# A change to a kernel

A Trainium2 kernel in raw Bass. Each change is traced through the code before it is run; then its result is given, and at the end why.

## The inputs

The reference program's inputs, by name, type and shape:

~~~text
x: float32 [8, 100, 512]
ctx_1024: float32 [8, 722, 512]
L0_xattn_w_q: float32 [512, 512]
L0_xattn_w_k: float32 [512, 512]
L0_xattn_w_v: float32 [512, 512]
L0_xattn_w_o: float32 [512, 512]
L0_ffn_gate_w: float32 [8, 512]
L0_ffn_balance_bias: float32 [8]
L0_ffn_w1: float32 [8, 1024, 512]
L0_ffn_w2: float32 [8, 512, 1024]
L1_xattn_Wq: float32 [512, 512]
L1_xattn_bq: float32 [512]
L1_xattn_Wk: float32 [512, 512]
L1_xattn_bk: float32 [512]
L1_xattn_Wv: float32 [512, 512]
L1_xattn_bv: float32 [512]
L1_xattn_Wo: float32 [512, 512]
L1_xattn_bo: float32 [512]
L1_ffn_Wg: float32 [8, 512]
L1_ffn_ln_scale: float32 [8, 512]
L1_ffn_ln_bias: float32 [8, 512]
L1_ffn_W1: float32 [8, 512, 128]
L1_ffn_b1: float32 [8, 128]
L1_ffn_W2: float32 [8, 128, 512]
L1_ffn_b2: float32 [8, 512]
~~~

## The kernel

This version passes the check below. Parts that the changes do not touch are left out, as marked.

~~~python
from contextlib import ExitStack
import concourse.bass as bass
import numpy as np
from concourse import mybir
NB, TQ, D = 8, 100, 512
NT = NB * TQ
NK = 722
NH, DH = 16, 32
NE = 8
HID0 = 1024
HID1 = 128
P = 128
C = D // P
HALF_K = NK // 2
HALF_T = NT // 2
KT_TILES = -(-NK // P)
LAST_K = NK - (KT_TILES - 1) * P
HT = HID0 // P
W_SCALE = 256.0
# ... lines 20 to 27 left out
STEPS = NH + 2
# ... lines 29 to 44 left out
def build(nc, a):
# ... lines 46 to 50 left out
    with ctx:
        def sb(name, shape, dt=fp32):
            return ctx.enter_context(nc.sbuf_tensor(name, shape, dt))
        def sem(name):
            return ctx.enter_context(nc.semaphore(name))
# ... lines 56 to 60 left out
        QT = xTf[:, :, :].rearrange("p c t -> p (c t)").bitcast(fp16).rearrange(
            "p (s c t) -> p s c t", s=2, c=C)
        W = sb("W", [P, 4, 2, C, D], fp16)
        ident = sb("ident", [P, P])
        ident16 = sb("ident16", [P, P], fp16)
        eid = sb("eid", [P, 1, NE])
# ... lines 67 to 72 left out
        lnbT = sb("lnbT", [P, C, NE])
        b1T = sb("b1T", [P, NE])
        biasH = sb("biasH", [P, NE])
# ... lines 76 to 93 left out
        KT = part(C * NK, fp16).rearrange("p (s g n) -> p s g n", s=2, g=C)
        kst_at = at[0]
        Kst = part(NH * NK // 2, fp16).rearrange("p (h n) -> p h n", h=NH)
        V = [part(KT_TILES * NH * DH, fp16).rearrange("p (t h s d) -> p t h s d", t=KT_TILES, h=NH, s=2)
# ... lines 98 to 102 left out
        PT = [part(KT_TILES * P, fp16).rearrange("p (s t q) -> p s t q", s=2, t=KT_TILES) for _ in range(2)]
# ... lines 104 to 107 left out
        Wf = [[stage_at(kst_at), stage_at(kst_at + C * D), stage_at(qst_at), out_stage],
              [stage_at(0), stage_at(C * NK), stage_at(2 * C * NK), out_stage]]
# ... lines 110 to 112 left out
        w1 = part(C * HID0, fp16).rearrange("p (s c n) -> p s c n", s=2, c=C)
# ... lines 114 to 120 left out
        g_s = part(NB * NE).rearrange("p (b e) -> p b e", b=NB)
        g_m = part(NB * 8).rearrange("p (b e) -> p b e", b=NB)
        g_i = part(NB * 8, u32).rearrange("p (b e) -> p b e", b=NB)
        g_f = part(NB * 8).rearrange("p (b e) -> p b e", b=NB)
        g_1 = part(NB * NE).rearrange("p (b e) -> p b e", b=NB)
        g_2 = part(NB * NE).rearrange("p (b e) -> p b e", b=NB)
        g_c = part(NB * NE).rearrange("p (b e) -> p b e", b=NB)
        g_h = part(NB * NE, fp16).rearrange("p (s b e) -> p s b e", s=2, b=NB)
        g_n = part(NB)
        assert at[0] <= AREA
        wf1 = wf.rearrange("p (c n) -> p c n", c=C)
        wfe = wf.rearrange("p (c e n) -> p c e n", c=C, e=NE)
        w1e = w1[:, :, :, :].rearrange("p s c (e n) -> p s c e n", e=NE)
        Wflat = W[:, :, :, :, :].rearrange("p w s c n -> p (w s c n)")
        b2f = Wflat[:, 0:2 * D].bitcast(fp32)
        b2h = Wflat[:, 2 * D:4 * D].rearrange("p (s n) -> p s n", s=2)
        maskT = Wflat[:, 4 * D:4 * D + NT]
        biasF = tok[:, 0:2, :]
# ... lines 139 to 149 stand in the diff
        q_ps, q_hi, q_lo = sem("q_ps"), sem("q_hi"), sem("q_lo")
        qst_in = [sem(f"qst_in{k}") for k in range(2)]
        kst_in = [sem(f"kst_in{k}") for k in range(2)]
        ctx_in, ctx_begun, ctx_hi, ctx_split = sem("ctx_in"), sem("ctx_begun"), sem("ctx_hi"), sem("ctx_split")
        ctx0_hi = sem("ctx0_hi")
        proj_ps, proj_hi, proj_lo = sem("proj_ps"), sem("proj_hi"), sem("proj_lo")
        scores, maxed, probs = sem("scores"), sem("maxed"), sem("probs")
        probsT, pt_hi, pt_lo = sem("probsT"), sem("pt_hi"), sem("pt_lo")
        pv, norm_chain, attn_rows, attn_out = sem("pv"), sem("norm_chain"), sem("attn_rows"), sem("attn_out")
        o_ps, o_add = sem("o_ps"), sem("o_add")
        g_ps, g_pre, g_exp, g_chain, g_done = sem("g_ps"), sem("g_pre"), sem("g_exp"), sem("g_chain"), sem("g_done")
        comb_ps, comb_out = sem("comb_ps"), sem("comb_out")
        wf_in, fw_hi, fw_split = sem("wf_in"), sem("fw_hi"), sem("fw_split")
# ... lines 163 to 165 left out
        b2_in, b2_hi, b2_split = sem("b2_in"), sem("b2_hi"), sem("b2_split")
        mask_ps, mask_out = sem("mask_ps"), sem("mask_out")
        bh_ps, bh_out, w1m_hi = sem("bh_ps"), sem("bh_out"), sem("w1m_hi")
        out_written = sem("out_written")
        OT_AT = {2 * k: k for k in range(NB - 1)}
        PROD_AT = {2 * k + 1 + i: (k, i) for k in range(NB - 1) for i in range(2)}
        ADD_AT = {2 * k + 3: k for k in range(NB - 1)}
        MOMENTS_AT = {2 * k + 4: k for k in range(NB - 1)}
        APPLY_AT = {2 * k + 6: k for k in range(6)}
        LNT_AT = {2 * k + 7: k for k in range(6)}
# ... lines 176 to 187 stand in the diff
        block = ctx.enter_context(nc.Block())
        @block.sync
        def _(sp):
            def load_weights(layer, k):
                sp.dma_start(Wf[layer][k], a[("wk", "wv", "wq", "wo")[k] + str(layer)]).then_inc(w_in[k], 16)
# ... lines 193 to 197 left out
            def stack_q(b, par):
                for r in range(3):
                    for j in range(4):
                        src = QT[32 * j:32 * j + 32, r // 2, :, bass.ds(b * TQ, TQ)]
# ... lines 202 to 284 left out
        def _(pool):
            def split_ctx(gb, par):
# ... lines 287 to 289 left out
                pool.wait_ge(ctx_hi, gb)
                nc.gpsimd.tensor_tensor(ctxH[par][:, 1, :, :], ctxF[:, :, :], ctxH[par][:, 0, :, :], ALU.subtract)\
                    .then_inc(ctx_split, 1)
            def norm_root(n, b):
# ... lines 294 to 299 stand in the diff
                if layer == 1:
                    pool.wait_ge(h_ps, 2 * HT * NE)
                    split_ctx(g0, 0)
                for b in range(NB):
                    norm_root(2 * layer, b)
                split_ctx(g0 + 1, 1)
                with pool.Fori(0, 3) as i:
                    for par in range(2):
# ... lines 308 to 315 stand in the diff
            def bank(k, rows, cols):
                return psum[0:rows, k, 0:cols]
            def rows_transpose(k, b, done):
                for c in range(C):
                    last = nc.tensor.transpose(psum[:, k, c * TQ:(c + 1) * TQ],
                                               tok[0:TQ, b, c * P:(c + 1) * P], ident[0:TQ, 0:TQ])
                last.then_inc(done, 1)
            def three(out, lhs, rhs, first=True, last=True):
                n = len(lhs)
                for c in range(n):
                    (lh, ll), (rh, rl) = lhs[c], rhs[c]
                    for k, (l_, r_) in enumerate(((lh, rh), (lh, rl), (ll, rh))):
                        ins = mm(out, l_, r_, start=first and c == 0 and k == 0,
# ... lines 329 to 412 left out
            def output_transpose(layer, k):
                if 4 <= k < NB - 1:
                    pe.wait_ge(ts_lo, NB * (2 * layer + 1) + k - 3)
                elif k == NB - 1:
                    pe.wait_ge(ts_lo, NB * (2 * layer + 1) + 6)
                elif k == 0:
                    pe.wait_ge(proj_lo, NB * (layer + 1) * NU)
                else:
                    pe.wait_ge(ot_lo, NB * layer + k)
                if layer == 0:
                    pe.wait_ge(attn_rows, 2 * k + 2)
                else:
                    pe.wait_ge(attn_out, k + 1)
                rows_transpose(J_BANK, k, ot_ps)
            def output_product(layer, k, half):
                if k == 0 and half == 0:
                    pe.wait_ge(w_split, w_count(layer, 3, 3))
                if half == 0:
                    pe.wait_ge(ot_lo, NB * layer + k + 1)
                    if k > 0:
                        pe.wait_ge(o_add, NB * layer + k)
                cs = (2 * half, 2 * half + 1)
                ins = three(bank(J_BANK + 1, TQ, D), [xT_of(c, slice(k * TQ, (k + 1) * TQ)) for c in cs],
                            [(W[:, 3, 0, c, :], W[:, 3, 1, c, :]) for c in cs], first=half == 0, last=half == 1)
                if half == 1:
                    ins.then_inc(o_ps, 1)
            def norm_transpose(layer, k):
                if k <= 3:
                    pe.wait_ge(ot_lo, NB * layer + k + 4)
                else:
                    pe.wait_ge(ts_lo, NB * (2 * layer + 1) + k)
                if k >= 6:
                    pe.wait_ge(ot_lo, NB * layer + NB)
                pe.wait_ge(ln_out, NB * (2 * layer + 1) + k + 1)
                rows_transpose(J_BANK, k, ts_ps)
            def attend(layer, gb, par, more):
                pe.wait_ge(qst_in[par], (gb - par) * 96 + 192)
                for s in range(STEPS):
                    if s < NH:
                        score(gb, par, s)
                    if 1 <= s <= NH:
                        probs_transpose(gb, s - 1)
                    if s >= 2:
                        values(gb, par, s - 2)
                    if more:
                        for u, c in CHUNKS_AT[s]:
                            project(layer, gb + 1, 1 - par, u, c)
                    elif s in PROD_AT:
                        output_product(layer, *PROD_AT[s])
                    if not more and s in OT_AT:
# ... lines 463 to 507 stand in the diff
                pe.wait_ge(fw_split, 2 * xe + 1)
                for n in range(2 * HT):
                    half, j = n // HT, n % HT
                    if not (first and n < 4):
                        pe.wait_ge(h_act, xe * 2 * HT + n - 3)
                    if first and n == HT:
                        pe.wait_ge(ts_lo, NB * (2 * layer + 2))
                    cols = slice(j * P, (j + 1) * P)
                    three(bank(n % 4, P, HALF_T), [(w1[:, 0, c, cols], w1[:, 1, c, cols]) for c in range(C)],
                          [xT_of(c, slice(half * HALF_T, (half + 1) * HALF_T)) for c in range(C)]).then_inc(h_ps, 1)
                    for job in between.get(("h", n), []):
                        job()
                pe.wait_ge(fw_split, 2 * xe + 2)
                for u in range(2 * C):
                    half, m = u // C, u % C
                    if not (first and u < 4):
                        pe.wait_ge(y_mul, xe * 2 * C + u - 3)
                    out = bank(4 + u % 4, P, HALF_T)
                    cols = slice(half * HALF_T, (half + 1) * HALF_T)
                    if layer == 1:
                        for s in range(2):
                            mm(out, b2h[0:NE, s, m * P:(m + 1) * P], maskT[0:NE, cols], start=s == 0, stop=False)
                    for j in range(HT):
                        if m == 0:
                            pe.wait_ge(h_lo, xe * 2 * HT + half * HT + j + 1)
                        ins = three(out, [(w2[:, 0, j, m * P:(m + 1) * P], w2[:, 1, j, m * P:(m + 1) * P])],
                                    [tuple(hc[:, s, j, cols] for s in range(2))],
                                    first=j == 0 and layer == 0, last=j == HT - 1)
                    ins.then_inc(y_ps, 1)
                    for job in between.get(("y", u), []):
                        job()
# ... lines 539 to 550 left out
            for layer in range(2):
                g0 = layer * NB
# ... lines 553 to 571 left out
                units(range(8, NU))
                pe.wait_ge(pad_set, layer + 1)
                with pe.Fori(0, 3) as i:
                    for par in range(2):
# ... lines 576 to 607 stand in the diff
        @block.scalar
        def _(act):
            copy = ACT.Copy
            def weight_high(layer, k, c):
# ... lines 612 to 617 stand in the diff
                    act.wait_ge(lns_scaled, 1)
                nc.scalar.activation(w1e[:, 0, c, e, :], wfe[:, c, e, :], copy, scale=lnsT[:, c, e:e + 1])\
                    .then_inc(w1m_hi, 1)
            def norm_high(n, b, k, keep):
                act.wait_ge(ts_ps, NB * n + b + 1)
                src = psum[:, k, 0:C * TQ].rearrange("p (c t) -> p c t", c=C)
                if keep:
                    nc.scalar.activation(xTf[:, :, b * TQ:(b + 1) * TQ], src, copy)
                nc.scalar.activation(xT[:, 0, :, b * TQ:(b + 1) * TQ], src, copy).then_inc(ts_hi, 1)
            def output_high(layer, b):
                act.wait_ge(ot_ps, NB * layer + b + 1)
                nc.scalar.activation(xT[:, 0, :, b * TQ:(b + 1) * TQ],
                                     psum[:, J_BANK, 0:C * TQ].rearrange("p (c t) -> p c t", c=C), copy)\
                    .then_inc(ot_hi, 1)
# ... lines 632 to 638 left out
            def unit_high(gb, par, u, very_first=False):
                act.wait_ge(proj_ps, gb * NU + u + 1)
                k = J_BANK + u % 2
                if UNITS[u][0] == "K":
# ... lines 643 to 645 left out
                    out, src = KT[:, 0, g, half * HALF_K:(half + 1) * HALF_K], psum[:, k, 0:HALF_K]
                else:
                    t = UNITS[u][1]
                    r = key_rows(t)
                    out, src = V[par][0:r, t, :, 0, :], psum[0:r, k, :].rearrange("p (h d) -> p h d", h=NH)
# ... lines 651 to 657 left out
            def probsT_high(gb, h):
                if h >= 2:
                    act.wait_ge(pv, gb * NH + h - 1)
                for k in range(2):
                    act.wait_ge(probsT, 2 * (gb * NH + h) + k + 1)
                    nc.scalar.activation(PT[h % 2][:, 0, 3 * k:3 * k + 3, 0:TQ],
                                         psum[:, T_BANK + k, 0:3 * TQ].rearrange("p (t q) -> p t q", t=3), copy)\
                        .then_inc(pt_hi, 1)
            def attend(layer, b, gb, par, more):
                last_batch = not more
                for s in range(STEPS + 1):
# ... lines 669 to 704 stand in the diff
                    if not (first and n < 4):
                        act.wait_ge(h_lo, xe * 2 * HT + n - 3)
                    src = psum[:, n % 4, 0:HALF_T]
# ... lines 708 to 721 stand in the diff
                xe = NE
                def high(n):
                    half, j = n // HT, n % HT
                    act.wait_ge(h_mul, xe * 2 * HT + n + 1 - 2 * HT * NE)
                    nc.scalar.activation(hc[:, 0, j, half * HALF_T:(half + 1) * HALF_T], hp[n % 2], copy)\
                        .then_inc(h_hi, 1)
                def gelu(n):
                    j = n % HT
                    act.wait_ge(h_ps, xe * 2 * HT + n + 1)
                    if n >= 2:
                        act.wait_ge(h_mul, n - 1)
                    nc.scalar.activation(hs[n % 2], psum[:, n % 4, 0:HALF_T], ACT.Gelu, scale=UNSCALE,
# ... lines 734 to 750 stand in the diff
            for layer in range(2):
                g0 = layer * NB
                def units(us):
                    for u in us:
                        unit_high(g0, 0, u, very_first=layer == 0)
                if layer == 0:
                    act.wait_ge(ctx_in, 16)
                    for c in range(C):
                        nc.scalar.activation(ctxH[0][:, 0, c, :], ctxF[:, c, :], copy).then_inc(ctx0_hi, 1)
# ... lines 760 to 775 left out
                with act.Fori(0, 3) as i:
                    for par in range(2):
                        attend(layer, 0, g0 + 2 * i + par, par, True)
# ... lines 779 to 793 stand in the diff
            v = nc.vector
            def low(out, src, scale, high):
                return v.scalar_tensor_tensor(out, src, scale, high, ALU.mult, ALU.subtract)
            def weight_low(layer, k, c):
                dve.wait_ge(w_hi, w_count(layer, k, c))
                low(W[:, k, 1, c, :], Wf[layer][k][:, c, :], W_SCALE, W[:, k, 0, c, :]).then_inc(w_split, 1)
            def block_low(c, e):
                dve.wait_ge(w1m_hi, NE * c + e + 1)
                ins = low(w1e[:, 1, c, e, :], wfe[:, c, e, :], lnsT[:, c, e:e + 1], w1e[:, 0, c, e, :])
# ... lines 803 to 806 left out
            def norm_moments(n, b):
                dve.wait_ge(ln_st, NB * n + b + 1)
                v.bn_aggr(mv[0:TQ, b, :], bst[0:TQ, b, :]).then_inc(ln_ag, 1)
            def norm_variance(n, b):
                dve.wait_ge(ln_ag, NB * n + b + 1)
                v.tensor_scalar(ve[0:TQ, b:b + 1], mv[0:TQ, b, 1:2], LN_EPS, None, ALU.add).then_inc(ln_var, 1)
            def norm_apply(n, b):
                dve.wait_ge(ln_rs, NB * n + b + 1)
                v.tensor_scalar(tok[0:TQ, b, :], x[0:TQ, b, :], mv[0:TQ, b, 0:1], rstd[0:TQ, b:b + 1],
                                ALU.subtract, ALU.mult).then_inc(ln_out, 1)
            def norm_low(n, b, k):
                dve.wait_ge(ts_hi, NB * n + b + 1)
                cols = slice(b * TQ, (b + 1) * TQ)
                low(xT[:, 1, :, cols], psum[:, k, 0:C * TQ].rearrange("p (c t) -> p c t", c=C), 1.0,
                    xT[:, 0, :, cols]).then_inc(ts_lo, 1)
# ... lines 822 to 826 left out
            def output_add(layer, b):
                dve.wait_ge(o_ps, NB * layer + b + 1)
                if layer == 1:
                    dve.wait_ge(bo_add, NB)
                v.scalar_tensor_tensor(x[0:TQ, b, :], psum[0:TQ, J_BANK + 1, :], UNSCALE, x[0:TQ, b, :],
                                       ALU.mult, ALU.add).then_inc(o_add, 1)
                dve.wait_ge(o_add, NB * layer + b + 1)
                norm_stats(2 * layer + 1, b)
# ... lines 835 to 863 left out
            def normalise(layer, b, gb, par, half):
# ... lines 865 to 867 left out
                v.tensor_reduce(red[0:TQ, :, :], psum[0:TQ, O_BANK + half, :].rearrange("q (h s d) -> q h d s", h=8, s=2),
                                AX.X, ALU.add).then_inc(norm_chain, 1)
# ... lines 870 to 872 left out
                v.tensor_tensor(out, red[0:TQ, :, :], rrec[0:TQ, :].unsqueeze(2).broadcast_to([TQ, 8, DH]), ALU.mult)\
                    .then_inc(attn_rows, 1)
            def value_bias(b, gb):
# ... lines 876 to 882 stand in the diff
                        row_max(gb, s)
                    if 1 <= s <= NH:
                        probsT_low(gb, s - 1)
                    if more and s >= 1:
# ... lines 887 to 890 left out
                    if last_batch:
# ... lines 892 to 895 left out
                        if s in ADD_AT:
                            output_add(layer, ADD_AT[s])
                        if s in MOMENTS_AT:
                            norm_moments(2 * layer + 1, MOMENTS_AT[s])
# ... lines 900 to 923 stand in the diff
            logits = psum[0:TQ, O_BANK, 0:NB * NE].rearrange("q (b e) -> q b e", b=NB)
            def route_two():
                dve.wait_ge(g_exp, 1)
                v.tensor_scalar(g_1[0:TQ, :, :], g_e[0:TQ, :, :], 1.0, None, ALU.add).then_inc(g_chain, 1)
                dve.wait_ge(g_chain, 1)
                v.reciprocal(g_s[0:TQ, :, :], g_1[0:TQ, :, :]).then_inc(g_chain, 1)
                dve.wait_ge(g_chain, 2)
                find_top(2, g_s)
                v.tensor_tensor(g_1[0:TQ, :, :], expert_ids, g_f[0:TQ, :, 0:1].broadcast_to(full),
                                ALU.is_equal).then_inc(g_chain, 1)
# ... lines 934 to 937 left out
                v.tensor_tensor(g_c[0:TQ, :, :], g_1[0:TQ, :, :], g_2[0:TQ, :, :], ALU.add).then_inc(g_chain, 1)
                v.tensor_scalar(g_n[0:TQ, :], g_n[0:TQ, :], 1e-6, None, ALU.add).then_inc(g_chain, 1)
                dve.wait_ge(g_chain, 10)
                v.tensor_tensor(g_1[0:TQ, :, :], g_c[0:TQ, :, :], g_s[0:TQ, :, :], ALU.mult).then_inc(g_chain, 1)
                v.reciprocal(g_m[0:TQ, :, 0], g_n[0:TQ, :]).then_inc(g_chain, 1)
                dve.wait_ge(g_chain, 12)
                v.tensor_tensor(g_c[0:TQ, :, :], g_1[0:TQ, :, :], g_m[0:TQ, :, 0:1].broadcast_to(full),
                                ALU.mult).then_inc(g_chain, 1)
                dve.wait_ge(g_chain, 13)
                v.tensor_copy(g_h[0:TQ, 0, :, :], g_c[0:TQ, :, :]).then_inc(g_chain, 1)
# ... lines 948 to 962 stand in the diff
                dve.wait_ge(y_ps, xe * 2 * C + u + 1)
                gates = comb[:, bass.ds(xe, 1), half * HALF_T:(half + 1) * HALF_T].rearrange("p o t -> p (o t)")
                v.scalar_tensor_tensor(ytmp[u % 2], psum[:, 4 + u % 4, 0:HALF_T], UNSCALE, gates, ALU.mult, ALU.mult)\
                    .then_inc(y_mul, 1)
            def y_sum(xe, u):
                half, m = u // C, u % C
                cols = slice(half * HALF_T, (half + 1) * HALF_T)
                dve.wait_ge(y_mul, xe * 2 * C + u + 1)
                v.tensor_tensor(yT[:, m, cols], yT[:, m, cols], ytmp[u % 2], ALU.add).then_inc(y_add, 1)
# ... lines 972 to 977 left out
            def w1_low(xe, k):
                dve.wait_ge(fw_hi, 8 * xe + k + 1)
                ins = low(w1[:, 1, k, :], wf1[:, k, :], W_SCALE, w1[:, 0, k, :])
                if k == C - 1:
                    ins.then_inc(fw_split, 1)
            def w2_low(xe, k, done):
                dve.wait_ge(fw_hi, done)
                ins = low(w2[:, 1, 2 * k:2 * k + 2, :].rearrange("p j n -> p (j n)"),
                          wf[:, 2 * k * D:(2 * k + 2) * D], W_SCALE,
# ... lines 987 to 992 stand in the diff
                        w1_low(xe, k)
                        y_pieces(xe - 1, (2 * k, 2 * k + 1))
                for n in range(2 * HT):
                    half, j = n // HT, n % HT
# ... lines 997 to 1003 stand in the diff
                        v.tensor_tensor(g_e[0:TQ, :, :], logits, bal[0:TQ, :, :].broadcast_to(full), ALU.add)\
                            .then_inc(g_pre, 1)
                        v.memset(yT[:, :, :], 0.0).then_inc(y_add, 2)
                    if first and n == 4:
                        route_two()
                    if n >= 8 and n % 2 == 0:
                        k = n // 2 - 4
                        w2_low(xe, k, 8 * xe + 4 + k + 1)
            def expert1():
                def low_half(n):
                    half, j = n // HT, n % HT
# ... lines 1015 to 1032 stand in the diff
                low_half(2 * HT - 1)
            def x_update(layer, b):
                dve.wait_ge(yt_ps, NB * layer + b + 1)
                v.tensor_tensor(x[0:TQ, b, :], psum[0:TQ, T_BANK + b % 2, :], x[0:TQ, b, :], ALU.add)\
# ... lines 1037 to 1048 left out
            for layer in range(2):
                g0 = layer * NB
# ... lines 1051 to 1053 left out
                if layer == 0:
                    for c in range(C):
                        dve.wait_ge(ctx0_hi, c + 1)
                        ins = v.tensor_tensor(ctxH[0][:, 1, c, :], ctxF[:, c, :], ctxH[0][:, 0, c, :], ALU.subtract)
# ... lines 1058 to 1096 left out
                else:
                    dve.wait_ge(bo_in, 16)
                    for b in range(NB):
                        v.tensor_tensor(x[0:TQ, b, :], x[0:TQ, b, :], boB[0:TQ, :], ALU.add).then_inc(bo_add, 1)
                for k in range(2):
                    v.memset(Pr[k][0:TQ, NK:KT_TILES * P], 0.0)
                    ins = v.memset(PT[k][:, :, :, TQ:P], 0.0)
                ins.then_inc(pad_set, 1)
                for u in range(8, NU):
                    unit(u)
# ... lines 1107 to 1135 stand in the diff
                            half, m = u // C, u % C
                            dve.wait_ge(y_ps, 2 * C * NE + u + 1)
                            v.tensor_scalar(yT[:, m, half * HALF_T:(half + 1) * HALF_T], psum[:, 4 + u % 4, 0:HALF_T],
                                            UNSCALE, None, ALU.mult).then_inc(y_mul, 1)
# ... lines 1140 to 1181 left out
~~~

## The check

Each version is built for the chip and then run in the instruction-level simulator with its race detector on. The run must end, and the outputs must be finite and agree with the reference within bounds. A version can fail by a data race, a semaphore race, a deadlock, NaN or inf, wrong values, a read of memory that it has not written, or a refusal by the build. The simulator fills memory that was never written with NaN and refuses most reads of bytes that still belong to an earlier tile.

## Change 1, to the kernel above

~~~diff
--- before.py
+++ after.py
@@ -139,11 +139,13 @@
         biasHi = tok[:, 2, :].bitcast(fp16).rearrange("p (s n) -> p s n", s=2)
         psum = ctx.enter_context(nc.psum_tensor("psum", [P, 8, 512], fp32))
         S_BANK, T_BANK, O_BANK, J_BANK = 0, 2, 4, 6
+        hidden_bias = psum[:, O_BANK, NB * NE:NB * NE + NE]
+        SPREAD_BANKS = (O_BANK + 1, J_BANK + 1)
         x_in, ident_in, small_in, bias_in = sem("x_in"), sem("ident_in"), sem("small_in"), sem("bias_in")
         bo_in, bo_add, const_set, bias_split = sem("bo_in"), sem("bo_add"), sem("const_set"), sem("bias_split")
         pad_set, id16_set, lns_scaled = sem("pad_set"), sem("id16_set"), sem("lns_scaled")
         w_in = [sem(f"w_in{k}") for k in range(4)]
-        w_hi, w_split = sem("w_hi"), sem("w_split")
+        w_hi, w_split, w_scaled = sem("w_hi"), sem("w_split"), sem("w_scaled")
         ln_st, ln_ag, ln_var, ln_rs, ln_out = sem("ln_st"), sem("ln_ag"), sem("ln_var"), sem("ln_rs"), sem("ln_out")
         ts_ps, ts_hi, ts_lo = sem("ts_ps"), sem("ts_hi"), sem("ts_lo")
         ot_ps, ot_hi, ot_lo = sem("ot_ps"), sem("ot_hi"), sem("ot_lo")
@@ -176,12 +178,16 @@
         def weight_chunks_at(s, layer, b):
             if b == NB - 2 and 8 <= s < 12:
                 return [(layer, 3, s - 8)]
-            if b == NB - 1 and layer == 0 and 6 <= s < 12:
-                return [(1, n // 4, n % 4) for n in (2 * (s - 6), 2 * (s - 6) + 1)]
+            if b == NB - 1 and layer == 0 and 3 <= s < 9:
+                return [(1, n // 4, n % 4) for n in (2 * (s - 3), 2 * (s - 3) + 1)]
+            return []
+        def expert_chunks_at(s, layer, b):
+            if layer == 0 and b == NB - 1 and 12 <= s < 16:
+                return [s - 12]
             return []
         def expert_blocks_at(s, layer, b):
-            if layer == 1 and b == NB - 1 and 6 <= s < 14:
-                return [(n // NE, n % NE) for n in range(4 * (s - 6), 4 * (s - 5))]
+            if layer == 1 and b == NB - 1 and 3 <= s < 11:
+                return [(n // NE, n % NE) for n in range(4 * (s - 3), 4 * (s - 2))]
             return []
         def w_count(layer, k, c):
             return 16 * layer + 4 * k + c + 1
@@ -294,6 +300,15 @@
                 pool.wait_ge(ln_var, NB * n + b + 1)
                 nc.gpsimd.tensor_tensor(rstd[0:TQ, b:b + 1], ve[0:TQ, b:b + 1], mhalf[0:TQ, :], ALU.pow)\
                     .then_inc(ln_rs, 1)
+            def weight_low(n, layer, k, c):
+                pool.wait_ge(w_scaled, n + 1)
+                nc.gpsimd.tensor_tensor(W[:, k, 1, c, :], Wf[layer][k][:, c, :], W[:, k, 0, c, :], ALU.subtract)\
+                    .then_inc(w_split, 1)
+            def w1_low(k):
+                pool.wait_ge(w_scaled, 3 * C + k + 1)
+                ins = nc.gpsimd.tensor_tensor(w1[:, 1, k, :], wf1[:, k, :], w1[:, 0, k, :], ALU.subtract)
+                if k == C - 1:
+                    ins.then_inc(fw_split, 1)
             pool.wait_ge(const_set, 1)
             for layer in range(2):
                 g0 = layer * NB
@@ -308,8 +323,16 @@
                         gb = g0 + 2 * i + par
                         pool.wait_ge(proj_ps, (gb + 1) * NU)
                         split_ctx(gb + 2, par)
-                for b in range(NB):
-                    norm_root(2 * layer + 1, b)
+                n = 0
+                for s in range(STEPS):
+                    for chunk in weight_chunks_at(s, layer, NB - 1):
+                        weight_low(n, *chunk)
+                        n += 1
+                    for k in expert_chunks_at(s, layer, NB - 1):
+                        w1_low(k)
+                    if s in MOMENTS_AT:
+                        norm_root(2 * layer + 1, MOMENTS_AT[s])
+                norm_root(2 * layer + 1, NB - 1)
         @block.tensor
         def _(pe):
             mm = nc.tensor.matmul
@@ -463,45 +486,54 @@
                         output_transpose(layer, OT_AT[s])
                     if not more and s in LNT_AT:
                         norm_transpose(layer, LNT_AT[s])
+                    if not more and layer == 1 and 12 <= s < 16:
+                        hidden_biases(2 * (s - 12))
+                    if not more and s == 16:
+                        for b in range(NB // 2):
+                            gate(layer, b)
             def gate(layer, b):
                 if b == 0:
                     pe.wait_ge(small_in, 16 * 8)
+                    pe.wait_ge(attn_rows, 2 * NB * (layer + 1) - 1)
                 pe.wait_ge(ts_lo, NB * (2 * layer + 1) + b + 1)
                 for c in range(C):
                     last = mm(psum[0:TQ, O_BANK, b * NE:(b + 1) * NE], xTf[:, c, b * TQ:(b + 1) * TQ],
                               gateT[:, layer, c, :], start=c == 0, stop=c == C - 1)
-                if b == NB - 1:
+                if b == NB - 1 or layer == 1 and b == NB // 2 - 1:
                     last.then_inc(g_ps, 1)
-            def hidden_biases():
-                pe.wait_ge(wf_in, 16 * (2 * NE + 1))
+            def hidden_biases(e0):
+                if e0 == 0:
+                    pe.wait_ge(wf_in, 16 * (2 * NE + 1))
+                    pe.wait_ge(attn_rows, 4 * NB - 1)
+                for e in (e0, e0 + 1):
+                    for c in range(C):
+                        last = mm(hidden_bias[:, e:e + 1], wf1[:, c, e * P:(e + 1) * P],
+                                  lnbT[:, c, e:e + 1], start=c == 0, stop=c == C - 1)
+                if e0 == NE - 2:
+                    last.then_inc(bh_ps, 1)
+            def spread_gates(layer, half):
+                pe.wait_ge(g_done, 1 if layer == 0 else 2 + half)
+                pe.wait_ge(id16_set, 1)
+                if half == 0:
+                    pe.wait_ge(o_add, NB * (layer + 1))
+                splits = 2 if layer == 0 else 1
                 for e in range(NE):
-                    for c in range(C):
-                        last = mm(psum[:, O_BANK + 1, e:e + 1], wf1[:, c, e * P:(e + 1) * P],
-                                  lnbT[:, c, e:e + 1], start=c == 0, stop=c == C - 1)
-                last.then_inc(bh_ps, 1)
-            def spread_gates(layer):
-                pe.wait_ge(g_done, layer + 1)
-                pe.wait_ge(id16_set, 1)
-                pe.wait_ge(ts_lo, NB * (2 * layer + 2))
-                halves = 2 if layer == 0 else 1
-                for e in range(NE):
-                    for half in range(2):
-                        n = 2 * e + half
-                        if n >= 2:
-                            pe.wait_ge(comb_out, 16 * layer + n - 1)
-                        for k in range(4):
-                            b = 4 * half + k
-                            for s in range(halves):
-                                last = mm(psum[:, J_BANK + n % 2, k * TQ:(k + 1) * TQ],
-                                          g_h[0:TQ, s, b, e:e + 1].broadcast_to([TQ, P]), ident16[0:TQ, 0:TQ],
-                                          start=s == 0, stop=s == halves - 1)
-                        last.then_inc(comb_ps, 1)
+                    n = half * NE + e
+                    if n >= 2:
+                        pe.wait_ge(comb_out, 16 * layer + n - 1)
+                    for k in range(4):
+                        b = 4 * half + k
+                        for s in range(splits):
+                            last = mm(psum[:, SPREAD_BANKS[n % 2], k * TQ:(k + 1) * TQ],
+                                      g_h[0:TQ, s, b, e:e + 1].broadcast_to([TQ, P]), ident16[0:TQ, 0:TQ],
+                                      start=s == 0, stop=s == splits - 1)
+                    last.then_inc(comb_ps, 1)
             def mask_rows():
+                pe.wait_ge(bh_out, 1)
+                pe.wait_ge(ts_lo, 4 * NB)
                 for half in range(2):
-                    if half == 0:
-                        pe.wait_ge(bh_out, 1)
                     for k in range(4):
-                        last = mm(psum[0:NE, O_BANK + half, k * TQ:(k + 1) * TQ], g_c[0:TQ, 4 * half + k, :],
+                        last = mm(psum[0:NE, O_BANK + 2 * half, k * TQ:(k + 1) * TQ], g_c[0:TQ, 4 * half + k, :],
                                   ident[0:TQ, 0:TQ], start=True, stop=True)
                     last.then_inc(mask_ps, 1)
             def expert(xe, first, layer, between):
@@ -576,32 +608,32 @@
                         attend(layer, g0 + 2 * i + par, par, True)
                 attend(layer, g0 + NB - 2, 0, True)
                 attend(layer, g0 + NB - 1, 1, False)
-                output_transpose(layer, NB - 1)
-                norm_transpose(layer, NB - 2)
-                for b in range(4):
-                    gate(layer, b)
-                output_product(layer, NB - 1, 0)
-                output_product(layer, NB - 1, 1)
-                for b in range(4, NB - 1):
-                    gate(layer, b)
+                def last_rows():
+                    output_transpose(layer, NB - 1)
+                def last_product():
+                    norm_transpose(layer, NB - 2)
+                    output_product(layer, NB - 1, 0)
+                    output_product(layer, NB - 1, 1)
+                    for b in range(4, NB - 1):
+                        gate(layer, b)
                 def last_norm():
                     norm_transpose(layer, NB - 1)
                 def last_gate():
                     gate(layer, NB - 1)
+                tail = {("h", 0): [last_rows], ("h", 1): [last_product], ("h", 2): [last_norm], ("h", 3): [last_gate]}
                 if layer == 0:
-                    expert(0, True, 0, {("h", 1): [last_norm], ("h", 2): [last_gate],
-                                        ("h", 9): [lambda: spread_gates(0)],
+                    expert(0, True, 0, {**tail, ("h", 9): [lambda: spread_gates(0, 0), lambda: spread_gates(0, 1)],
                                         ("h", 15): [lambda: pe.wait_ge(comb_out, 16)]})
                     with pe.Fori(1, NE) as e:
                         expert(e, False, 0, {})
                 else:
-                    hidden_biases()
                     def before_output():
                         pe.wait_ge(comb_out, 32)
                         pe.wait_ge(mask_out, 2)
                         pe.wait_ge(b2_split, 1)
                     expert(NE, True, 1, {
-                        ("h", 1): [last_norm, last_gate], ("h", 3): [lambda: spread_gates(1), mask_rows],
+                        **tail, ("h", 3): [last_gate, lambda: spread_gates(1, 0)],
+                        ("h", 6): [lambda: spread_gates(1, 1), mask_rows],
                         ("h", 15): [before_output],
                         ("y", 5): [lambda b=b: y_rows(1, b) for b in range(4)],
                         ("y", 7): [lambda b=b: y_rows(1, b) for b in range(4, 8)]})
@@ -612,6 +644,8 @@
                 if c == 0:
                     act.wait_ge(w_in[k], 16 * (layer + 1))
                 nc.scalar.activation(W[:, k, 0, c, :], Wf[layer][k][:, c, :], copy, scale=W_SCALE).then_inc(w_hi, 1)
+            def rescale(weights):
+                nc.scalar.activation(weights, weights, copy, scale=W_SCALE).then_inc(w_scaled, 1)
             def block_high(c, e):
                 if c == 0 and e == 0:
                     act.wait_ge(wf_in, 16 * (2 * NE + 1))
@@ -669,36 +703,43 @@
                     if more and s >= 1:
                         for u in ENDS_AT[s - 1]:
                             unit_high(gb + 1, 1 - par, u)
+                    if last_batch and s - 1 in OT_AT:
+                        output_high(layer, OT_AT[s - 1])
+                    if last_batch and s - 1 in LNT_AT:
+                        norm_high(2 * layer + 1, LNT_AT[s - 1], J_BANK, True)
                     if 1 <= s <= NH:
                         probsT_high(gb, s - 1)
                     if s < NH:
                         probabilities(gb, par, s)
-                    if last_batch and s - 1 in OT_AT:
-                        output_high(layer, OT_AT[s - 1])
-                    if last_batch and s - 1 in LNT_AT:
-                        norm_high(2 * layer + 1, LNT_AT[s - 1], J_BANK, True)
-                    for chunk in weight_chunks_at(s, layer, b):
-                        weight_high(*chunk)
+                    for lay, k, c in weight_chunks_at(s, layer, b):
+                        weight_high(lay, k, c)
+                        if last_batch:
+                            act.wait_ge(w_hi, w_count(lay, k, c))
+                            rescale(Wf[lay][k][:, c, :])
                     for c, e in expert_blocks_at(s, layer, b):
                         block_high(c, e)
+                    for k in expert_chunks_at(s, layer, b):
+                        w1_high(0, k)
+                        act.wait_ge(fw_hi, k + 1)
+                        rescale(wf1[:, k, :])
             def piece_high(xe, which, k, out, src):
                 act.wait_ge(wf_in, 16 * (2 * xe + which + 1))
                 nc.scalar.activation(out, src, copy, scale=W_SCALE).then_inc(fw_hi, 1)
-            def w1_high(xe):
-                for k in range(C):
-                    piece_high(xe, 0, k, w1[:, 0, k, :], wf1[:, k, :])
+            def w1_high(xe, k):
+                piece_high(xe, 0, k, w1[:, 0, k, :], wf1[:, k, :])
             def w2_high(xe, k):
                 piece_high(xe, 1, k, w2[:, 0, 2 * k:2 * k + 2, :],
                            wf[:, 2 * k * D:(2 * k + 2) * D].rearrange("p (j n) -> p j n", j=2))
-            def comb_out_of(layer):
-                for n in range(2 * NE):
-                    e, half = n // 2, n % 2
+            def comb_out_of(layer, half):
+                for e in range(NE):
+                    n = half * NE + e
                     act.wait_ge(comb_ps, 16 * layer + n + 1)
                     nc.scalar.activation(comb[:, e, half * HALF_T:(half + 1) * HALF_T],
-                                         psum[:, J_BANK + n % 2, 0:HALF_T], copy).then_inc(comb_out, 1)
+                                         psum[:, SPREAD_BANKS[n % 2], 0:HALF_T], copy).then_inc(comb_out, 1)
             def expert0(xe, first):
                 if not first:
-                    w1_high(xe)
+                    for k in range(C):
+                        w1_high(xe, k)
                 for n in range(2 * HT):
                     half, j = n // HT, n % HT
                     act.wait_ge(h_ps, xe * 2 * HT + n + 1)
@@ -708,14 +749,15 @@
                     nc.scalar.activation(hs[n % 4], src, ACT.Silu, scale=UNSCALE)
                     nc.scalar.activation(hc[:, 0, j, half * HALF_T:(half + 1) * HALF_T], src, ACT.Silu,
                                          scale=UNSCALE).then_inc(h_act, 1)
-                    if first and n == 1:
-                        norm_high(1, NB - 1, J_BANK, True)
+                    if first and n in (0, 2):
+                        norm_high(1, NB - 2 + n // 2, J_BANK, True)
                     if first and n == 4:
                         act.wait_ge(g_pre, 1)
                         nc.scalar.activation(g_e[0:TQ, :, :], g_e[0:TQ, :, :], ACT.Exp, scale=-1.0)\
                             .then_inc(g_exp, 1)
                     if first and n == 9:
-                        comb_out_of(0)
+                        comb_out_of(0, 0)
+                        comb_out_of(0, 1)
                     if n >= 8 and n % 2 == 0:
                         w2_high(xe, n // 2 - 4)
             def expert1():
@@ -734,17 +776,22 @@
                                          bias=biasH[:, j:j + 1]).then_inc(h_act, 1)
                 act.wait_ge(bh_out, 1)
                 gelu(0)
+                norm_high(3, NB - 2, J_BANK, True)
                 gelu(1)
+                act.wait_ge(b2_in, 16)
+                nc.scalar.activation(b2h[0:NE, 0, :], b2f[0:NE, :], copy, scale=W_SCALE).then_inc(b2_hi, 1)
                 norm_high(3, NB - 1, J_BANK, True)
-                comb_out_of(1)
-                for half in range(2):
-                    act.wait_ge(mask_ps, half + 1)
-                    nc.scalar.activation(maskT[0:NE, half * HALF_T:(half + 1) * HALF_T],
-                                         psum[0:NE, O_BANK + half, 0:HALF_T], copy).then_inc(mask_out, 1)
+                comb_out_of(1, 0)
                 high(0)
                 for n in range(2, 2 * HT):
                     gelu(n)
                     high(n - 1)
+                    if n == 6:
+                        comb_out_of(1, 1)
+                        for half in range(2):
+                            act.wait_ge(mask_ps, half + 1)
+                            nc.scalar.activation(maskT[0:NE, half * HALF_T:(half + 1) * HALF_T],
+                                                 psum[0:NE, O_BANK + 2 * half, 0:HALF_T], copy).then_inc(mask_out, 1)
                     if n >= 8 and n % 2 == 0:
                         w2_high(xe, n // 2 - 4)
                 high(2 * HT - 1)
@@ -779,15 +826,11 @@
                 attend(layer, NB - 2, g0 + NB - 2, 0, True)
                 attend(layer, NB - 1, g0 + NB - 1, 1, False)
                 output_high(layer, NB - 1)
-                norm_high(2 * layer + 1, NB - 2, J_BANK, True)
                 if layer == 0:
-                    w1_high(0)
                     expert0(0, True)
                     with act.Fori(1, NE) as e:
                         expert0(e, False)
                 else:
-                    act.wait_ge(b2_in, 16)
-                    nc.scalar.activation(b2h[0:NE, 0, :], b2f[0:NE, :], copy, scale=W_SCALE).then_inc(b2_hi, 1)
                     expert1()
         @block.vector
         def _(dve):
@@ -876,7 +919,7 @@
                 dve.wait_ge(attn_rows, 2 * gb + 2)
                 rows = tok[0:TQ, bass.ds(b, 1), :].rearrange("q o d -> q (o d)")
                 v.tensor_tensor(rows, rows, bvB[0:TQ, :], ALU.add).then_inc(attn_out, 1)
-            def attend(layer, b, gb, par, more, peeled=False):
+            def attend(layer, b, gb, par, more, split_out=False):
                 last_batch = not more
                 for s in range(STEPS + 1):
                     if s < NH:
@@ -900,24 +943,26 @@
                             norm_variance(2 * layer + 1, MOMENTS_AT[s])
                         if s in APPLY_AT:
                             norm_apply(2 * layer + 1, APPLY_AT[s])
-                    if peeled:
-                        for chunk in weight_chunks_at(s, layer, b):
+                    if split_out:
+                        for chunk in weight_chunks_at(s, layer, NB - 2):
                             weight_low(*chunk)
-                        for c, e in expert_blocks_at(s, layer, b):
+                    if last_batch:
+                        for c, e in expert_blocks_at(s, layer, NB - 1):
                             block_low(c, e)
                 normalise(layer, b, gb, par, 1)
                 if layer == 1:
                     value_bias(b, gb)
-            def find_top(n, src):
-                for b in range(NB):
+            def find_top(n, src, bs=range(NB)):
+                for b in bs:
                     last = v.max(g_m[0:TQ, b, :], src[0:TQ, b, :])
                 last.then_inc(g_chain, 1)
                 dve.wait_ge(g_chain, n + 1)
-                for b in range(NB):
+                for b in bs:
                     last = v.max_index(g_i[0:TQ, b, :], g_m[0:TQ, b, :], src[0:TQ, b, :])
                 last.then_inc(g_chain, 1)
                 dve.wait_ge(g_chain, n + 2)
-                v.tensor_copy(g_f[0:TQ, :, :], g_i[0:TQ, :, :]).then_inc(g_chain, 1)
+                rows = slice(bs[0], bs[-1] + 1)
+                v.tensor_copy(g_f[0:TQ, rows, :], g_i[0:TQ, rows, :]).then_inc(g_chain, 1)
                 dve.wait_ge(g_chain, n + 3)
             full = [TQ, NB, NE]
             expert_ids = eid[0:TQ, :, :].broadcast_to(full)
@@ -948,15 +993,18 @@
                 dve.wait_ge(g_chain, 14)
                 v.tensor_tensor(g_h[0:TQ, 1, :, :], g_c[0:TQ, :, :], g_h[0:TQ, 0, :, :], ALU.subtract)\
                     .then_inc(g_done, 1)
-            def route_one():
-                dve.wait_ge(g_ps, 2)
-                v.tensor_copy(g_s[0:TQ, :, :], logits).then_inc(g_chain, 1)
-                dve.wait_ge(g_chain, 15)
-                find_top(15, g_s)
-                v.tensor_tensor(g_c[0:TQ, :, :], expert_ids, g_f[0:TQ, :, 0:1].broadcast_to(full),
-                                ALU.is_equal).then_inc(g_chain, 1)
-                v.tensor_tensor(g_h[0:TQ, 0, :, :], expert_ids, g_f[0:TQ, :, 0:1].broadcast_to(full),
-                                ALU.is_equal).then_inc(g_done, 1)
+            def route_one(half):
+                bs = range(4 * half, 4 * half + 4)
+                rows = slice(bs[0], bs[-1] + 1)
+                n = 14 + 5 * half
+                dve.wait_ge(g_ps, 2 + half)
+                v.tensor_copy(g_s[0:TQ, rows, :], logits[:, rows, :]).then_inc(g_chain, 1)
+                dve.wait_ge(g_chain, n + 1)
+                find_top(n + 1, g_s, bs)
+                ids = eid[0:TQ, :, :].broadcast_to([TQ, 4, NE])
+                best = g_f[0:TQ, rows, 0:1].broadcast_to([TQ, 4, NE])
+                v.tensor_tensor(g_c[0:TQ, rows, :], ids, best, ALU.is_equal).then_inc(g_chain, 1)
+                v.tensor_tensor(g_h[0:TQ, 0, rows, :], ids, best, ALU.is_equal).then_inc(g_done, 1)
             def y_scale(xe, u):
                 half, m = u // C, u % C
                 dve.wait_ge(y_add, xe * 2 * C + u + 1)
@@ -987,6 +1035,11 @@
                           w2[:, 0, 2 * k:2 * k + 2, :].rearrange("p j n -> p (j n)"))
                 if k == C - 1:
                     ins.then_inc(fw_split, 1)
+            def last_rows(layer):
+                output_add(layer, NB - 1)
+                norm_moments(2 * layer + 1, NB - 1)
+                norm_variance(2 * layer + 1, NB - 1)
+                norm_apply(2 * layer + 1, NB - 1)
             def expert0(xe, first):
                 if not first:
                     for k in range(C):
@@ -997,7 +1050,11 @@
                     dve.wait_ge(h_act, xe * 2 * HT + n + 1)
                     cols = slice(half * HALF_T, (half + 1) * HALF_T)
                     v.tensor_tensor(hc[:, 1, j, cols], hs[n % 4], hc[:, 0, j, cols], ALU.subtract).then_inc(h_lo, 1)
+                    if first and n == 0:
+                        norm_low(1, NB - 2, J_BANK)
                     if first and n == 1:
+                        last_rows(0)
+                    if first and n == 2:
                         norm_low(1, NB - 1, J_BANK)
                     if first and n == 3:
                         dve.wait_ge(g_ps, 1)
@@ -1015,18 +1072,26 @@
                     cols = slice(half * HALF_T, (half + 1) * HALF_T)
                     dve.wait_ge(h_hi, n + 1)
                     v.tensor_tensor(hc[:, 1, j, cols], hp[n % 2], hc[:, 0, j, cols], ALU.subtract).then_inc(h_lo, 1)
+                dve.wait_ge(bh_ps, 1)
+                v.tensor_tensor(biasH[:, :], hidden_bias, b1T[:, :], ALU.add).then_inc(bh_out, 1)
+                norm_low(3, NB - 2, J_BANK)
+                last_rows(1)
+                route_one(0)
                 norm_low(3, NB - 1, J_BANK)
-                route_one()
+                dve.wait_ge(b2_hi, 1)
+                low(b2h[0:NE, 1, :], b2f[0:NE, :], W_SCALE, b2h[0:NE, 0, :]).then_inc(b2_split, 1)
                 for n in range(2 * HT):
                     half, j = n // HT, n % HT
                     dve.wait_ge(h_act, NE * 2 * HT + n + 1)
-                    dve.wait_ge(comb_out, 16 + 2 * j + half + 1)
+                    dve.wait_ge(comb_out, 16 + n + 1)
                     if n >= 2:
                         dve.wait_ge(h_lo, NE * 2 * HT + n - 1)
                     v.tensor_tensor(hp[n % 2], hs[n % 2], comb[:, j, half * HALF_T:(half + 1) * HALF_T], ALU.mult)\
                         .then_inc(h_mul, 1)
                     if n >= 1:
                         low_half(n - 1)
+                    if n == 1:
+                        route_one(1)
                     if n >= 9 and n % 2 == 1:
                         k = (n - 9) // 2
                         w2_low(NE, k, 8 * NE + k + 1)
@@ -1107,29 +1172,16 @@
                 with dve.Fori(0, 3) as i:
                     for par in range(2):
                         attend(layer, 2 * i + par, g0 + 2 * i + par, par, True)
-                attend(layer, NB - 2, g0 + NB - 2, 0, True, peeled=True)
-                attend(layer, NB - 1, g0 + NB - 1, 1, False, peeled=True)
-                n1 = 2 * layer + 1
+                attend(layer, NB - 2, g0 + NB - 2, 0, True, split_out=True)
+                attend(layer, NB - 1, g0 + NB - 1, 1, False)
+                norm_apply(2 * layer + 1, NB - 2)
                 output_low(layer, NB - 1)
-                norm_apply(n1, NB - 2)
-                norm_low(n1, NB - 2, J_BANK)
-                if layer == 0:
-                    for k in range(C):
-                        w1_low(0, k)
-                output_add(layer, NB - 1)
-                norm_moments(n1, NB - 1)
-                norm_variance(n1, NB - 1)
-                norm_apply(n1, NB - 1)
                 if layer == 0:
                     expert0(0, True)
                     with dve.Fori(1, NE) as e:
                         expert0(e, False)
                     y_pieces(NE - 1, range(2 * C))
                 else:
-                    dve.wait_ge(bh_ps, 1)
-                    v.tensor_tensor(biasH[:, :], psum[:, O_BANK + 1, 0:NE], b1T[:, :], ALU.add).then_inc(bh_out, 1)
-                    dve.wait_ge(b2_hi, 1)
-                    low(b2h[0:NE, 1, :], b2f[0:NE, :], W_SCALE, b2h[0:NE, 0, :]).then_inc(b2_split, 1)
                     expert1()
                     for us, bs in ((range(0, 6), range(0, 4)), (range(6, 8), range(4, 8))):
                         for u in us:
~~~

### Trace

1. Hunks in order.
- PSUM and semaphores: `hidden_bias` is bank 4, columns 64..71; `SPREAD_BANKS` is (5, 7); new semaphore `w_scaled`.
- Schedules: layer-1 weight chunks move to s=3..8, expert blocks to s=3..10; new `expert_chunks_at` at s=12..15.
- Pool: `weight_low`, `w1_low`, and `norm_root` interleaved over s.
- PE: `hidden_biases` in four calls and gates 0..3 inside the last `attend`; a second layer-1 `g_ps` increment; `spread_gates` by half; mask rows in banks 4 and 6; tail jobs at h0..h3.
- ACT: `rescale` in place, output and norm highs moved up, `comb_out_of` by half, b2 moved.
- DVE: split work removed, `route_one` by half, `last_rows`, bias, b2 and norm work moved.

2. Arithmetic of the rescale. The old low part was `Wf*W_SCALE - W hi`. Now ACT writes `W hi`, waits `w_hi` at its own count, then runs `activation(weights, weights, copy, scale=W_SCALE)` and raises `w_scaled`; Pool subtracts `W hi`. Scaling by 256 is exact in fp32 here, so the value is unchanged. The Pool operands are all SBUF, as in `split_ctx`. `w_scaled` runs 1..12 for the chunks and 13..16 for w1; Pool waits `n + 1` and `3 * C + k + 1`, which match. Closed.

3. `w_split` now has two writers. Can Pool's increments satisfy PE's wait for 16 in layer 0? The first 12, then DVE's four at NB-2 (s=8..11), make 16. Pool's first needs ACT at NB-1, s=3, which follows DVE's later row maxima through the scores chain; DVE is strict FIFO. Pool's 12 make 28, and DVE's layer-1 chunks come after whole batches that need them. `fw_split`: Pool gives 1; DVE's w2 gives 2 only after `h_act`, behind PE's wait for 1. No mixed increment found.

4. Could ACT's w1 writes at s=12 meet Pool's reads of the staged layer-1 weights, if the regions alias? The layout lines are left out. Pool's last chunk is at s=8, before `norm_root` for k=2 in that step. `APPLY_AT` takes k=2 at s=10 and `LNT_AT` at s=11; ACT does that `norm_high` at s=12, now ahead of `w1_high(0, 0)`. That supplies a chain from Pool's later instruction to ACT's write. The loads' waits are left out, so nothing is concluded about them.

5. Does ACT's moved `output_high` deadlock? At ACT step s it wants PE's transpose from step s-1. PE there needs scores s-1, probs s-2 and values s-3, all served by ACT step s-2. Where PE step 2k waits `ts_lo` for k-4, DVE step 2k needs ACT's `probsT_high(2k-1)`, served by PE's earlier transpose in that step. No cycle. Pool's `norm_root(4)` at s=12 follows `w1_low(0)`, fed by ACT step 12; DVE applies it at s=14. Last trip: k=6 at s=16, applied after `attend`. Closed.

6. Layer-0 tail. h0 issues the last transpose; h1 the norm transpose of 6 and product 7; h2 the transpose of 7; h3 the last gate. ACT does `norm_high` at n=0 and 2; DVE `norm_low(6)` at n=0, `last_rows` at n=1, `norm_low(7)` at n=2, and waits `g_ps` at n=3. Each wait has an earlier producer. First expert reads cover batches 0..3, and gates 0..3 already waited their `ts_lo`. Closed.

7. Layer-1 routing counts. Half 0: copy makes `g_chain` 15, `find_top(15)` makes 18, `g_c` makes 19. Half 1: 20, then 23, then 24. `g_done` becomes 2, then 3, as `2 + half` asks. `comb_out`: n = half*8 + e, and DVE waits `16 + n + 1` for j, half with HT = NE = 8; consistent. At h6 PE waits `g_done` 3, raised after DVE's n=1; ACT's second `comb_out_of` at n=6 needs `h_ps` 7, raised before the h6 jobs. No deadlock.

8. Banks 5, 6 and 7. Spread writes bank 5 after routing, hence after normalisation, and bank 7 after `o_add`. Mask half 1 writes bank 6 after `ts_lo` 32; half 0 writes bank 4 after `g_done` 3. `before_output` waits `comb_out` 32 and `mask_out` 2. Closed.

9. Bank 4 in layer 1: who reads while PE still writes? The first `hidden_biases` call waits `attn_rows` 31, so the attention half has left. Gates 0..3 at s=16 precede the last `pv`, so they finish before DVE leaves `attend`. Then DVE runs `v.tensor_tensor(biasH[:, :], hidden_bias, b1T[:, :], ALU.add)` after `bh_ps` 1. PE's next writes there are gates 4..6 in `last_product`. Gate 4 waits `ts_lo` 29 and gate 5 waits 30; both were raised in `attend`. The preceding transpose waits `ot_lo` 16, raised before the bias read. Nothing makes gates 4 and 5 wait for `bh_out`. Previously the bias was in bank 5, away from the gates.

10. The second reader is closer in time. After `o_ps` PE goes straight to gates 4..6: gate 6 needs `ts_lo` 31, which `norm_low(3, NB - 2, J_BANK)` raised before `last_rows(1)`. DVE meanwhile runs `output_add`, moments, variance and apply, then `route_one(0)`: `dve.wait_ge(g_ps, 2 + half)` is 2, already met by gate 3. Its `v.tensor_copy(g_s[0:TQ, rows, :], logits[:, rows, :])` reads bank 4, columns 0..31, while gates 4..6 write columns 32..55. No semaphore joins gate 6 to that read; only gate 7 is held, by `ts_lo` 32 after it.

11. Do disjoint columns excuse it? The Trainium skill's PSUM page says that a TensorE write and a VectorE read in one bank × quadrant collide even at disjoint columns, and to guard by bank. Both accesses cover partitions 0..99. The gates are twelve fp32 matmuls against a short chain of DVE and Pool steps, so overlap is possible, not certain. In layer 0 the only logits read waits for the last gate, so only layer 1 is exposed.

12. Weighing. Counts, values and progress close. The unclosed items are the bank-4 pairs: the bias read against gates 4 and 5, and, closer in time, `route_one(0)` against gates 4..6. A detector that looks only at bytes would let it pass; one that judges by bank and order stops it in layer 1. The forecast is a PSUM bank conflict.

Verdict before the run: it fails with a data race (chance of passing: 40 in 100).

### Result

The version failed with a data race.

~~~text
PsumBankConflict: PSUM bank conflict (core 0): PE WRITE(psum) and the earlier DVE READ(psum) both use PSUM bank 4, partitions 0-31, and nothing orders them: the earlier instruction is DVE instruction #1732 and engine PE is only synchronized with DVE instructions through #1731.
Prior Instruction I-13847 : DVE TensorTensor wait:S[bh_ps]>=1 out=[dt.float32@biasH_set:[[8, 128], [1, 8]]] in=[dt.float32@psum_set+2112:[[4096, 128], [1, 8]], dt.float32@b1T_set:[[8, 128], [1, 8]]] op=AluOpType.add  update:S[bh_out]++1
Current Instruction I-8121 :  PE Matmult wait:S[ts_lo]>=29 out=[dt.float32@psum_set+2080:[[4096, 100], [1, 8]]] in=[dt.float32@gateT_set+32:[[64, 128], [1, 8]], dt.float32@xTf_set+400:[[3200, 128], [1, 100]]] start_tensor_calc=True stop_tensor_calc=False tile_size=(128, 128) tile_position=(0, 0) 
~~~

## Trying a fix

Steps 9 and 10 found it: PE's write with `ts_lo` 29 at offset 2080 is gate 4 of layer 1, and the earlier DVE read at 2112 is `hidden_bias`. A repair must hold gates 4..6 until both DVE reads are over, `route_one(0)`'s copy included; that copy is `g_chain` 15.

~~~diff
--- before.py
+++ after.py
@@ -615,4 +615,6 @@
                     output_product(layer, NB - 1, 0)
                     output_product(layer, NB - 1, 1)
+                    if layer == 1:
+                        pe.wait_ge(g_chain, 15)
                     for b in range(4, NB - 1):
                         gate(layer, b)
~~~

The copy follows the bias read on DVE, so `g_chain` 15 orders both before gate 4; gate 7 follows on PE. No cycle appears: the copy needs `g_ps` 2 from gate 3 and `last_rows(1)`, whose `o_ps` comes from the product before the wait. Later `g_chain` increments follow the counted ones on DVE. The mask writes to bank 4 already follow `g_done` 3. The remaining risk is a fault further on in layer 1 that this one hid. Chance of passing: 85 in 100.

The patched version passed the check.

The run bears out that one wait behind both DVE reads closes the conflict, in the simulator; it was not run on a chip. The patch cures the fault with a real wait. It also puts gates 4..6 behind `last_rows(1)` on DVE, because the copy stands behind it. The copy itself waits only for `g_ps` 2, so it could also stand before `last_rows(1)`. The word "must" before the patch is too strict: the copy could instead wait for gate 6, and the bias could keep a bank without gates.

## Why change 1 failed

The rule is that two engines may not use one PSUM bank × quadrant at the same time, even at disjoint columns. It is on the Trainium skill's PSUM page, where an actual overlap raises `PSUM_COLLISION`; the check needs only missing order. Before the change the bias had a bank without gates, and layer 1's logits copy waited for the last gate. Whether these accesses overlap on a chip was not run.

The trace in hindsight. Step 9 decided it: the message names the pair that it left without a wait. Step 10's second pair, the logits copy against gates 4..6, also had no semaphore in the failing version; no run reported it, and its "closer in time" is not run. The patched version orders both pairs. The doubt in step 12, whether a detector would look only at bytes, is settled: it judges bank and order. Step 4 left the staging loads open because their lines are not printed, and step 12 omits them from its unclosed items; the patched version met no fault there, in the simulator.

To carry over. When a change moves a PSUM result into a bank that another engine still writes, or lets a read start before the last write to its bank, check by bank × quadrant, not by column, that each write there is ordered before or after the read, as the PSUM page's rule to semaphore-guard by bank × quadrant asks.
